# A change to a kernel

A Trainium2 kernel in raw Bass. Each change is traced through the code before it is run; then its result is given, and at the end why.

## The inputs

From the reference program:

~~~python
kernel_name = 'mk_seq_postln_d2_jaxref_r4_39dff5'
~~~

The reference program's inputs, by name, type and shape:

~~~text
L0_attn_x: float32 [2, 2048, 256]
L0_attn_wq: float32 [256, 256]
L0_attn_wk: float32 [64, 256]
L0_attn_wv: float32 [64, 256]
L0_attn_wo: float32 [256, 256]
L0_ffn_router_w: float32 [256, 8]
L0_ffn_router_b: float32 [8]
L0_ffn_w_c_fc: float32 [8, 256, 1024]
L0_ffn_b_c_fc: float32 [8, 1, 1024]
L0_ffn_w_gate: float32 [8, 256, 1024]
L0_ffn_b_gate: float32 [8, 1, 1024]
L0_ffn_w_c_proj: float32 [8, 1024, 256]
L0_ffn_b_c_proj: float32 [8, 1, 256]
L1_attn_wq: float32 [256, 256]
L1_attn_w_down: float32 [256, 128]
L1_attn_wk_up: float32 [128, 256]
L1_attn_wv_up: float32 [128, 256]
L1_attn_wo: float32 [256, 256]
L1_ffn_wqkv: float32 [2, 256, 1536]
L1_ffn_q_scale: float32 [2, 64]
L1_ffn_k_scale: float32 [2, 64]
L1_ffn_wo: float32 [2, 512, 256]
L1_ffn_ln_g: float32 [2, 256]
L1_ffn_ln_b: float32 [2, 256]
L1_ffn_w1: float32 [2, 256, 1364]
L1_ffn_b1: float32 [2, 1364]
L1_ffn_w2: float32 [2, 682, 256]
L1_ffn_b2: float32 [2, 256]
~~~

## The kernel

This version passes the check below. Parts that the changes do not touch are left out, as marked.

~~~python
from contextlib import ExitStack
import numpy as np
import concourse.bass as bass
from concourse import mybir
F32 = mybir.dt.float32
F32R = mybir.dt.float32r
BF16 = mybir.dt.bfloat16
U32 = mybir.dt.uint32
ALU = mybir.AluOpType
ACT = mybir.ActivationFunctionType
AX = mybir.AxisListType.X
ds = bass.ds
P = 128
B, S, D = 2, 2048, 256
# ... lines 15 to 17 left out
CH = 512
CPB = S // CH
SUB = CH // P
NH, HD = 16, 16
GRP = 4
NG = NH // GRP
# ... lines 24 to 29 left out
class Semaphores:
    def __init__(self, nc):
        self.nc, self.taken, self.new = nc, [], []
# ... lines 33 to 36 left out
    def start(self):
        for s, first in self.new:
            if first:
                self.nc.gpsimd.sem_inc(s, first)
            self.taken.append(s)
        self.nc.all_engine_barrier()
        self.new = []
    def clear(self):
        self.nc.all_engine_barrier()
        self.nc.clear_and_free_semaphores(self.taken)
        self.nc.all_engine_barrier()
        self.taken = []
def wait_apart(eng, semaphore, value, fence):
    eng.wait_ge(semaphore, value + 1)
    eng.sem_inc(fence, 1)
def layer0_projections(nc, sem, xT, wqT, wkT, wvT, qh, ql, kh, kl, vs):
    NKD = NKV * HD
    STORES = 2 * KC + 2 + SUB
    with ExitStack() as ctx:
        sb = lambda n, s, t: ctx.enter_context(nc.sbuf_tensor("A_" + n, s, t))
# ... lines 57 to 69 left out
        fence = sem("A_fence")
# ... lines 71 to 75 left out
        def _(pool):
            for w, src in ((wq, wqT), (wk, wkT), (wv, wvT)):
                pool.dma_start(w[:], src.rearrange("(kc p) n -> p kc n", p=P)).then_inc(w_in, 16)
            with pool.Fori(0, TOK // CH // 2) as pair:
                for u in range(2):
                    wait_apart(pool, x_used, pair * 2 + u + 1, fence)
                    pool.dma_start(x[:, u], xT_v[:, :, ds(pair * (2 * CH) + u * CH, CH)]).then_inc(x_in[u], 16)
        @block.tensor
        def _(pe):
            pe.sem_inc(x_used, 2)
# ... lines 86 to 120 left out
        def _(dve):
            dve.sem_inc(banks_used, 2)
# ... lines 123 to 148 left out
                            sp.dma_start(vs_v[ds(b, 1), ds(col + s * P, P)].rearrange("o t g e -> (o t) g e"),
                                         v[:, u, s]).then_inc(stored[u], 16)
            for u in range(2):
                sp.wait_ge(stored[u], 16 * STORES * (TOK // CH // 2) + 1)
def attention(nc, sem, tag, nk, page, qh, ql, kh, kl, vs, ident, ot, zeros):
    R = 3 * HD
    PAR = GRP // 2
# ... lines 156 to 162 stand in the diff
    SC = 1.0 / HD ** 0.5
    steps = []
    for qc in range(NC4):
        whole, outer, middle = ([(SUB * qc + x, x * P, x * P) for x in xs] for xs in ((0,), (1, 3), (2,)))
        outer[0] = (SUB * qc + 1, P, 0)
        if qc == 0:
            steps += [(qc, parts) for parts in (whole, middle, outer)]
        else:
            for x, parts in enumerate((middle, outer, whole, None)):
                steps += [(qc, [(kb, 0, 0)]) for kb in range(qc * x, qc * (x + 1))]
                steps += [(qc, parts)] if parts else []
    NS = len(steps)
    chunk_of = [qc for qc, _ in steps]
    first = [t == 0 or chunk_of[t - 1] != chunk_of[t] for t in range(NS)]
# ... lines 177 to 192 stand in the diff
    late_of = {}
    for c in reversed(range(NC4)):
        at = close[c] + TURN_BEHIND
        late_of[c] = int(at >= len(order))
        order.insert(at % len(order), ("turn", c))
    cut = [NE * (t + AHEAD) // NS for t in range(NS + 1)]
# ... lines 199 to 215 stand in the diff
    after = [[] for _ in range(NE)]
    last_of = {c: (0, 0, 0) for c in range(NC4)}
# ... lines 218 to 227 stand in the diff
    for c in range(NC4):
        e = last_of[c][0] + 1
        after[e % NE].append(("fold", c, e // NE))
    def exists(k, back):
        return not isinstance(k, int) or 0 <= k - back < NIT
    def window(i, t):
        return [(i + e // NE, e % NE) for e in range(cut[t], cut[t + 1])]
    opening = [(0, e) for e in range(cut[0])]
    with ExitStack() as ctx:
        sb = lambda n, s, t: ctx.enter_context(nc.sbuf_tensor(tag + n, s, t))
        qs = [sb(f"qs{i}", [P, NC4, PAR, CH], F32R) for i in range(2)]
        ks = [sb(f"ks{i}", [P, NA, S], F32R) for i in range(2)]
        v = [sb(f"v{i}", [P, NQ, nk, VW], F32) for i in range(2)]
        p = sb("p", [P, PSLOTS, GRP, CH], F32)
        o = sb("o", [P, 2, CH], F32)
        mpart = sb("mpart", [P, 2, PAR, NQ, NC4 + 1], F32)
        mfold = sb("mfold", [P, 2, PAR, SUB], F32)
# ... lines 245 to 250 stand in the diff
        psc = ctx.enter_context(nc.psum_tensor(tag + "psc", [P, GRP, CH], F32))
        po = ctx.enter_context(nc.psum_tensor(tag + "po", [P, CH], F32))
        pm = [ctx.enter_context(nc.psum_tensor(f"{tag}pm{i}", [P, CH], F32)) for i in range(RING)]
        c_in, ready = sem(tag + "c_in", 0), sem(tag + "ready")
# ... lines 255 to 260 stand in the diff
        s_done, pv_done = sem(tag + "s_done"), sem(tag + "pv_done")
        e_done = [sem(f"{tag}e_done{i}") for i in range(2)]
        cleared = sem(tag + "cleared")
        zeroed, zeros_out = sem(tag + "zeroed"), sem(tag + "zeros_out")
        o_done, o_out = sem(tag + "o_done"), [sem(f"{tag}o_out{i}") for i in range(2)]
        sem.start()
        block = ctx.enter_context(nc.Block())
        def masked(t):
            return sum(2 * (kb >= SUB * qc) for qc, parts in steps[:t] for kb, _, _ in parts)
        def span(t):
            parts = steps[t][1]
            return slice(min(at for _, _, at in parts), max(at + CH - off for _, off, at in parts))
        CLEARS = masked(NS)
        LOADS = 2 * 6 + 1
# ... lines 275 to 281 left out
        def static(i, n):
            return isinstance(i, int) and i == n
        @block.gpsimd
        def _(pool):
            pool.dma_start(idf[:], ident).then_inc(c_in, 16)
            def load(i, s):
                q_rows = lambda a: a[ds(i * (GRP * HD), GRP * HD), :].rearrange("(a b e) (c t) -> b e c a t", b=2, e=HD, t=CH)
                k_rows = lambda a, u: (a[ds(i * HD, HD), :].unsqueeze(1) if nk == 1 else
                                       a[ds(i * (GRP * HD), GRP * HD), :].rearrange("(a b e) t -> b e a t", b=2, e=HD)[u])
                for u in range(2):
                    for r, (a, c) in enumerate(((qh, kh), (ql, kh), (qh, kl))):
                        rows = slice(64 * u + r * HD, 64 * u + (r + 1) * HD)
                        pool.dma_start(qs[s][rows].bitcast(F32), q_rows(a)[u]).then_inc(q_in[s], 16)
                        pool.dma_start(ks[s][rows].bitcast(F32), k_rows(c, u)).then_inc(q_in[s], 16)
                pool.dma_start(v[s][:], vs[ds(i * S, S), :].rearrange("(kb p) (h e) -> p kb h e", p=P, e=VW)
                               ).then_inc(q_in[s], 16)
            def clear(i, t):
                qc, parts = steps[t]
                for pr in range(2):
                    wait_apart(pool, e_done[pr], i * NS + t + 1, fence)
                    for kb, off, at in parts:
                        if page == 1:
                            tile = p[:, t % PSLOTS, 2 * pr:2 * pr + 2, at:at + P]
                            pool.affine_select(out=tile, in_=tile, pattern=[[0, 2], [1, P]], compare_op=ALU.is_ge,
                                               fill=0.0, base=0, channel_multiplier=-1).then_inc(cleared, 1)
                        else:
# ... lines 308 to 313 stand in the diff
                for u in range(2):
# ... lines 315 to 320 stand in the diff
                d = number[e]
                if clears is not None:
                    wait_apart(pool, cleared, clears, fence)
                wait_apart(pool, d_out, k * ND + d + 1, fence)
                tile = dm[:, d % DSLOTS]
                if page == 1:
                    pool.affine_select(out=tile, in_=tile, pattern=[[0, 2 * PAR], [-1, P]], compare_op=ALU.is_ge,
                                       fill=-3e38, base=0, channel_multiplier=1).then_inc(d_cut, 1)
                else:
                    for q in range(page, P, page):
                        last = pool.memset(tile[q - page:q, :, q:P], -3e38)
                    last.then_inc(d_cut, 1)
            def split(k, e, clears):
                for kind, c, back in after[e]:
                    if kind != "fold" or not exists(k, back):
                        continue
                    if clears is not None:
                        wait_apart(pool, cleared, clears, fence)
                    wait_apart(pool, folded, (k - back) * NC4 + c + 1, fence)
                    wait_apart(pool, mt_done, (k - back) * NC4 + c, fence)
                    parts = m[:, 0:2 * GRP * SUB].rearrange("p (b r n) -> p r b n", b=2, r=2)
                    whole = mfold[:].rearrange("p b a j -> p b (a j)")
                    pool.tensor_copy(parts[:, 0], whole).then_inc(m_hi, 1)
                    wait_apart(pool, m_hi, (k - back) * NC4 + c + 1, fence)
                    pool.tensor_tensor(parts[:, 1], whole, parts[:, 0].bitcast(F32), ALU.subtract).then_inc(m_all, 1)
                    wait_apart(pool, m_all, (k - back) * NC4 + c + 1, fence)
            for k, e in opening:
                cut_diagonal(k, e, None)
                split(k, e, None)
            def body(i, s, half):
                for t, (qc, parts) in enumerate(steps):
                    if parts[0][0] >= SUB * qc:
                        clear(i, t)
# ... lines 354 to 359 stand in the diff
            all_iterations(pool, body)
        @block.sync
        def _(sp):
            def m_row(k, e, s):
                c = number[e]
                sp.wait_ge(mr_done, (k - late[e]) * NC4 + c + 2)
                s = (s + late[e]) % 2
                for u in range(2):
                    sp.dma_start(qs[s][64 * u + R:64 * u + R + 2, c].bitcast(F32).rearrange("r a (j t) -> r (a j) t", t=P),
                                 mrow[u * GRP * SUB:(u + 1) * GRP * SUB]).then_inc(m_in, 16)
# ... lines 370 to 372 left out
            for k, e in opening:
                if ring[e][0] == "turn" and exists(k, late[e]):
                    m_row(k, e, 0)
            def body(i, s, half):
                for t, qc in enumerate(chunk_of):
                    for x in range(cut[t], cut[t + 1]):
                        k, e = i + x // NE, x % NE
                        if ring[e][0] == "turn" and exists(k, late[e]):
                            m_row(k, e, (s + x // NE) % 2)
                    if static(i, 0):
# ... lines 383 to 385 left out
                    if t and first[t - 1]:
                        if qc:
                            out(i, qc - 1)
                        elif not static(i, 0):
# ... lines 390 to 396 left out
        def _(pe):
            def free(k, e):
                for back in range(1, 2 * NE):
                    g = e - back
                    kk, n = k + g // NE, g % NE
                    if isinstance(kk, int) and kk < 0:
                        return
# ... lines 404 to 411 stand in the diff
                    pe.wait_ge(mr_done, (kk - late[n]) * NC4 + number[n] + 2)
            def event(k, e, s):
                kind, what = ring[e]
                if not exists(k, late[e]):
                    return
                t = pm[slots[e]]
                free(k, e)
# ... lines 419 to 424 stand in the diff
                    parts = [(h, q, q * P, P) for h in (u, u + 2) for q in (qb, qb + 1)]
                else:
                    qb, kc, w, heads = what
                    parts = [(h, qb, kc * CH, w) for h in heads]
                for n, (h, q, first, w) in enumerate(parts):
                    rows = slice(64 * (h % 2), 64 * (h % 2) + R)
                    last = pe.matmul(t[:, n * w:(n + 1) * w],
                                     qs[s][rows, q // SUB, h // 2, q % SUB * P:(q % SUB + 1) * P],
                                     ks[s][rows, h // 2 % NA, first:first + w], start=True, stop=True)
                last.then_inc(s_max, 1)
            def weigh(i, s, t):
# ... lines 436 to 442 left out
                for kb, off, at in parts:
                    for h in range(GRP):
                        last = pe.matmul(po[VW * h:VW * (h + 1), off:CH], v[s][:, kb, h % nk],
                                         p[:, t % PSLOTS, h, at:at + CH - off], start=first[t], stop=final[t],
                                         skip_group_check=True)
                last.then_inc(pv_done, 1)
            def body(i, s, half):
                for t, (qc, parts) in enumerate(steps):
                    if first[t]:
                        pe.wait_ge(m_in, (i * NC4 + qc + 1) * 32 + 1)
                    def some(a, z):
                        for x in range(cut[t] + a, min(cut[t] + z, cut[t + 1])):
                            nxt, e = x // NE, x % NE
                            if nxt and e == 0 and exists(i + 1, 0):
                                pe.wait_ge(q_in[1 - s], half * (16 * LOADS) + 16 * LOADS)
                            event(i + nxt, e, (s + nxt) % 2)
                    for pr in range(2):
                        pe.wait_ge(e_done[pr], i * NS + t + 1)
                        for kb, off, at in parts:
                            for h in (2 * pr, 2 * pr + 1):
                                rows = slice(64 * (h % 2), 64 * (h % 2) + R + 2)
                                score = pe.matmul(psc[:, h, at:at + CH - off],
                                                  ks[s][rows, h // 2 % NA, kb * P:(kb + 1) * P],
                                                  qs[s][rows, qc, h // 2, off:CH], start=True, stop=True)
# ... lines 467 to 470 left out
                    elif not static(i, 0):
# ... lines 472 to 474 left out
            pe.wait_ge(q_in[0], 16 * LOADS)
            for k, e in opening:
                event(k, e, 0)
            all_iterations(pe, body)
            weigh(NIT - 1, (NIT - 1) % 2, NS - 2)
            weigh(NIT - 1, (NIT - 1) % 2, NS - 1)
        @block.scalar
# ... lines 482 to 488 stand in the diff
                    act.wait_ge(s_max, k * NI + issued[e] + 2)
                    if not static(k, 0) or d >= DSLOTS:
                        act.wait_ge(d_max, k * ND + d + 2 - DSLOTS)
                    act.activation(dm[:, d % DSLOTS], pm[slots[e]][:].rearrange("p (n k) -> p n k", k=P), ACT.Copy
                                   ).then_inc(d_out, 1)
                else:
                    c = number[e]
                    act.wait_ge(mt_done, (k - late[e]) * NC4 + c + 2)
                    act.wait_ge(m_in, (k - late[e]) * (NC4 * 32) + c * 32 + 1)
                    act.activation(mrow[:], pm[slots[e]][0:2 * GRP * SUB, 0:P], ACT.Copy, scale=-1.0).then_inc(mr_done, 1)
            def copy_out(i, qc):
                act.wait_ge(pv_done, i * NS + sum(c <= qc for c in chunk_of) + 1)
                if not (static(i, 0) and qc < 2):
# ... lines 502 to 505 left out
            def body(i, s, half):
                for t, qc in enumerate(chunk_of):
                    for pr in range(2):
                        act.wait_ge(s_done, (i * NS + t) * 2 + pr + 2)
                        if not static(i, 0) or t >= PSLOTS:
                            act.wait_ge(pv_done, i * NS + t + 2 - PSLOTS)
                        act.activation(p[:, t % PSLOTS, 2 * pr:2 * pr + 2, span(t)],
                                       psc[:, 2 * pr:2 * pr + 2, span(t)],
                                       ACT.Exp, scale=SC).then_inc(e_done[pr], 1)
                    if t and first[t - 1]:
                        if qc:
                            copy_out(i, qc - 1)
                        elif not static(i, 0):
# ... lines 519 to 524 left out
        def _(dve):
            def event(k, e):
                kind, what = ring[e]
                if kind == "piece" and exists(k, 0):
                    qb, kc, w, heads = what
                    a, z = heads[0] // 2, heads[-1] // 2 + 1
                    dve.wait_ge(s_max, k * NI + issued[e] + 2)
# ... lines 532 to 537 stand in the diff
                    if kind == "reduce":
                        qb, u = ring[x][1]
                        d = number[x]
                        dve.wait_ge(d_cut, (k - back) * ND + d + 2)
                        dve.tensor_reduce(mpart[:, u, :, qb:qb + 2, NC4],
                                          dm[:, d % DSLOTS].rearrange("p (a q) k -> p a q k", q=2), AX, ALU.max
                                          ).then_inc(d_max, 1)
                    else:
                        dve.wait_ge(max_done, (k - back) * NP + last_of[x][1] + 1)
                        dve.wait_ge(d_max, (k - back) * ND + last_of[x][2] + 1)
                        dve.wait_ge(m_all, (k - back) * NC4 + x + 1)
                        dve.tensor_reduce(mfold[:].rearrange("p b a j -> p (b a) j"),
                                          mpart[:, :, :, x * SUB:(x + 1) * SUB].rearrange("p b a q k -> p (b a) q k"),
                                          AX, ALU.max).then_inc(folded, 1)
            dve.memset(mpart[:], -3e38)
# ... lines 553 to 557 left out
            def body(i, s, half):
# ... lines 559 to 565 left out
ROWS = B * CAP
# ... lines 567 to 569 left out
        self.eng, self.sem, self.per, self.n, self.base = eng, semaphore, per, 0, 0
    def start(self, i):
        self.base, self.n = i * self.per, 0
# ... lines 573 to 578 left out
def attention_output(nc, sem, tag, ot, woT, x_src, X, ident, router, xp, inverse):
    with ExitStack() as ctx:
        sb = lambda n, s, t: ctx.enter_context(nc.sbuf_tensor(tag + n, s, t))
# ... lines 582 to 601 left out
        var_done, sd_done, n_done = sem(tag + "var"), sem(tag + "sd"), sem(tag + "n_done")
        t_done, xt_done, lg_done = sem(tag + "t"), sem(tag + "xt"), sem(tag + "lg")
        x_copied, st_done, dch, fence = sem(tag + "xc"), sem(tag + "st"), sem(tag + "dch"), sem(tag + "fence")
# ... lines 605 to 633 left out
        def _(pool):
# ... lines 635 to 642 left out
            pool.sem_inc(c_ready, 1)
            def body(n, b, pair, u):
                wait_apart(pool, a_in[u], b * (CPB // 2 * 64) + pair * 64 + 63, fence)
                wait_apart(pool, mm_done, n, fence)
                pool.tensor_tensor(cx[:, u], num[:, u], den[:, u], ALU.mult).then_inc(c_ready, 1)
            chunks(pool, body)
        @block.tensor
        def _(pe):
# ... lines 651 to 659 left out
            def logits(n):
                if router:
                    pe.wait_ge(n_done, n + 2)
# ... lines 663 to 675 left out
        def _(act):
            act.wait_ge(eps_set, 2)
            def body(n, b, pair, u):
                act.wait_ge(var_done, n + 2)
                act.activation(sd[:], mv[:, :, 1], ACT.Sqrt, bias=eps[:]).then_inc(sd_done, 1)
                act.wait_ge(n_done, n + 2)
# ... lines 682 to 694 left out
        def _(dve):
# ... lines 696 to 699 left out
            def body(n, b, pair, u):
                ch.start(n)
                dve.wait_ge(mm_done, n + 2)
                for k in range(2):
                    last = dve.tensor_tensor(y[:, 2 * k:2 * k + 2], pb[k][:].rearrange("p (s c) -> p s c", c=D),
                                             X[:, ds(n * SUB + 2 * k, 2), :], ALU.add)
# ... lines 706 to 709 left out
                dve.sem_inc(fence, 1)
# ... lines 711 to 720 left out
                for s in range(SUB):
                    last = dve.tensor_scalar(xn[:, s], y[:, s], mv[:, s, 0:1], rs[:, s:s + 1], ALU.subtract, ALU.mult)
                    if s == SUB - 1:
                        last.then_inc(n_done, 1)
# ... lines 725 to 727 left out
            def keep_logits(n):
                if router:
                    dve.wait_ge(lg_done, n + 2)
                    dve.tensor_tensor(router[2][:, ds(n * SUB, SUB), :],
                                      pb[4][:, 0:SUB * E_].rearrange("p (s e) -> p s e", e=E_),
                                      rb[:].unsqueeze(1).to_broadcast([P, SUB, E_]), ALU.add).then_inc(lg_kept, 1)
# ... lines 734 to 754 left out
def route(nc, sem, LG, tri, iota8, ones, slot_s, slot_g, prob):
# ... lines 756 to 758 left out
    with ExitStack() as ctx:
        sb = lambda n, s, t: ctx.enter_context(nc.sbuf_tensor("D_" + n, s, t))
# ... lines 761 to 765 left out
        on = sb("on", [P, P], F32)
# ... lines 767 to 771 left out
        base = sb("base", [P, B, NK, QT], F32)
# ... lines 773 to 799 left out
        def _(dve):
# ... lines 801 to 827 left out
            while step < SEQ:
                dve.tensor_copy(c[:, :, 0:step], a[:, :, 0:step])
                link(dve.tensor_tensor(c[:, :, step:SEQ], a[:, :, step:SEQ], a[:, :, 0:SEQ - step], ALU.add))
                a, c, step = c, a, step * 2
            link(dve.tensor_tensor(pos[:], pc[:].rearrange("p (b s e) -> p b s e", b=B, e=E_), a[:], ALU.add))
            link(dve.tensor_tensor(c[:], pos[:], oh[:].rearrange("p b k t e -> p b (k t) e"), ALU.mult))
            link(dve.tensor_reduce(pf[:].rearrange("p b k t -> p b (k t)"), c[:], AX, ALU.add))
            for b in range(B):
                for k in range(NK):
                    last = dve.tensor_scalar(base[:, b, k], ixf[:, k, b * QT:(b + 1) * QT], float(ROWS),
                                             float(b * CAP - 1), ALU.mult, ALU.add)
            link(last)
            link(dve.tensor_scalar(of[:], pf[:], float(CAP), float(E_ * ROWS), ALU.is_gt, ALU.mult))
            link(dve.tensor_scalar(g[:], pf[:], float(CAP), None, ALU.min))
            link(dve.tensor_tensor(of[:], of[:], pf[:], ALU.add))
            dve.tensor_tensor(slot_s[:], of[:], base[:], ALU.add)
            dve.tensor_tensor(slot_g[:], g[:], base[:], ALU.add)
            dve.wait_ge(e2_done, 2)
            link(dve.tensor_scalar(den[:], e2[:], 1.0, None, ALU.add))
            link(dve.reciprocal(prob[:, 0], den[:]))
            link(dve.tensor_tensor(prob[:, 1], e2[:], prob[:, 0], ALU.mult))
# ... lines 849 to 851 left out
def experts(nc, sem, X, slot_s, ein, eout, wfc, bfc, wgate, bgate, wproj, bproj, ident):
# ... lines 853 to 859 left out
    with ExitStack() as ctx:
        sb = lambda n, s, t: ctx.enter_context(nc.sbuf_tensor("E_" + n, s, t))
# ... lines 862 to 885 left out
        o_out, fence = sem("E_out"), sem("E_fence")
# ... lines 887 to 890 left out
        def _(pool):
# ... lines 892 to 898 left out
            def load_rows(e, s):
                rows = e * ROWS
                pool.dma_start(xin[:, s, 0:XT - 1], ein[ds(rows, (XT - 1) * P), :].rearrange("(t p) c -> p t c", p=P)
                               ).then_inc(x_in[s], 16)
                pool.dma_start(xin[0:LAST, s, XT - 1], ein[ds(rows + (XT - 1) * P, LAST), :]).then_inc(x_in[s], 16)
# ... lines 904 to 912 left out
            def following(e, s):
                wait_apart(pool, plo_done, e * WG, fence)
# ... lines 915 to 930 left out
        def number(pair, s, c):
            return pair * (2 * NCH) + s * NCH + c
        @block.tensor
        def _(pe):
            pe.wait_ge(c_in, 16)
            def turn(pair, s, c):
# ... lines 937 to 939 left out
                pe.wait_ge(xt_done, number(pair, s, c) + 1)
# ... lines 941 to 946 left out
            def body(pair, s, c, nxt):
                q, (t, k) = number(pair, s, c), chunks[c]
                w = width(t, k)
                pe.wait_ge(xt_done, q + 2)
                for ht in range(HT):
# ... lines 952 to 954 left out
                    for i, bank in enumerate((pH, pG)):
                        for kc in range(KC):
                            for j, (pw, px) in enumerate(PARTS):
# ... lines 958 to 960 left out
                if nxt:
                    turn(*nxt)
# ... lines 963 to 965 left out
                for ht in range(HT):
                    pe.wait_ge(a_done, q * HT + ht + 4)
                    for j in range(k):
                        r = min(P, ROWS - (t + j) * P)
                        for i, (pa, pw) in enumerate(PARTS):
# ... lines 971 to 975 left out
            every(pe, turn, body)
        @block.scalar
        def _(act):
            def rows_hi(pair, s, c):
                q, w = number(pair, s, c), width(*chunks[c])
# ... lines 981 to 990 left out
            def body(pair, s, c, nxt):
                q, w = number(pair, s, c), width(*chunks[c])
                if c == 0:
                    act.wait_ge(w_in[s], pair * (16 * W_LOADS) + 16 * W_LOADS)
                    act.wait_ge(hg_done, q * HT + 1)
                    for g in range(WG):
                        cols = slice(g * WC, (g + 1) * WC)
                        act.activation(wfg_p[0][:, :, :, cols], wfg[:, :, :, cols], ACT.Copy).then_inc(whi_done, 1)
                for ht in range(HT):
# ... lines 1000 to 1006 left out
                    if c == 0 and ht < WG:
                        part = slice(ht * (HT // WG), (ht + 1) * (HT // WG))
# ... lines 1009 to 1014 left out
        def _(dve):
            for s in (z_done, a_done, s_done):
                dve.sem_inc(s, 2)
            def rows_lo(pair, s, c):
                q, w = number(pair, s, c), width(*chunks[c])
# ... lines 1020 to 1028 left out
            def body(pair, s, c, nxt):
                q, (t, k) = number(pair, s, c), chunks[c]
                e, w = pair * 2 + s, width(t, k)
                if c == 0:
                    for g in range(WG):
                        cols = slice(g * WC, (g + 1) * WC)
# ... lines 1035 to 1037 left out
                for ht in range(HT):
                    dve.wait_ge(hs_done, q * HT + ht + 2)
                    dve.wait_ge(s_done, q * HT + ht + 2)
                    dve.scalar_tensor_tensor(z[:, ht % 2, 0:w], pG[ht % 2][:, 0:w], bg[:, s, ht:ht + 1],
                                             hs[:, ht % 2, 0:w], ALU.add, ALU.mult).then_inc(z_done, 1)
                    if ht:
                        low(q, ht - 1, w)
                    if c == 0 and ht < WG:
                        part = slice(ht * (HT // WG), (ht + 1) * (HT // WG))
# ... lines 1047 to 1054 left out
                for j in range(k):
                    r = min(P, ROWS - (t + j) * P)
                    last = dve.tensor_tensor(ob[0:r, j], pO[j // 2][0:r, j % 2 * D:(j % 2 + 1) * D], bp[0:r, s], ALU.add)
# ... lines 1058 to 1060 left out
        def _(sp):
            sp.dma_start(idf[:], ident).then_inc(c_in, 16)
            with sp.Fori(0, E_) as e:
                for c, (t, k) in enumerate(chunks):
                    w = width(t, k)
                    sp.wait_ge(o_done, e * NCH + c + 2)
                    rows = e * ROWS + t * P
                    whole = k if w == k * P else k - 1
                    sp.dma_start(eout[ds(rows, whole * P), :].rearrange("(t p) c -> p t c", p=P), ob[:, 0:whole]
                                 ).then_inc(o_out, 16)
                    if whole < k:
                        sp.dma_start(eout[ds(rows + whole * P, LAST), :], ob[0:LAST, whole]).then_inc(o_out, 16)
            sp.wait_ge(o_out, 16 * (NCH + 1) * E_ + 1)
def combine_and_project(nc, sem, X, eout, slot_g, prob, cos, sin, wq, wqs, wdown, wk, wks, wv, ident,
# ... lines 1075 to 1079 left out
    with ExitStack() as ctx:
        sb = lambda n, s, t: ctx.enter_context(nc.sbuf_tensor("F_" + n, s, t))
# ... lines 1082 to 1092 left out
        wt = {n: sb("w" + n, [P, KC, D], F32) for n in ("q", "qs")}
        wd = sb("wd", [P, KC, LAT], F32)
        wkt = {n: sb("w" + n, [LAT, D], F32) for n in ("k", "ks", "v")}
# ... lines 1096 to 1105 left out
        var_done, sd_done, n_done, x_copied = sem("F_var"), sem("F_sd"), sem("F_n"), sem("F_xc")
        t_done, xt_done, l_done, lat_done = sem("F_t"), sem("F_xt"), sem("F_l"), sem("F_lat")
        r_mm, r_read, r_done, hi_done, lo_done = sem("F_rmm"), sem("F_rr"), sem("F_r"), sem("F_hi"), sem("F_lo")
        v_mm, v_done, stored, fence = sem("F_vmm"), sem("F_v"), sem("F_st"), sem("F_fence")
# ... lines 1110 to 1134 left out
        def _(pe):
            pe.wait_ge(c_in, 16 * 9)
            def turn(n):
                pe.wait_ge(n_done, n + 2)
# ... lines 1139 to 1143 left out
            def body(n, b, c, nxt):
# ... lines 1145 to 1149 left out
                for j in range(RJ):
# ... lines 1151 to 1154 left out
                    for i, name in enumerate(("q", "qs") if j < KC else ("k", "ks")):
# ... lines 1156 to 1163 left out
                if nxt is not None:
                    turn(nxt)
# ... lines 1166 to 1169 left out
            skewed(pe, turn, body)
        @block.scalar
        def _(act):
            act.wait_ge(eps_set, 3)
            def deviation(n):
                act.wait_ge(var_done, n + 2)
                act.activation(sd[:], mv[:, :, 1], ACT.Sqrt, bias=eps[:]).then_inc(sd_done, 1)
                act.wait_ge(n_done, n + 2)
# ... lines 1178 to 1188 left out
            def body(n, b, c, nxt):
# ... lines 1190 to 1195 left out
                for j in range(RJ):
                    act.wait_ge(r_done, n * RJ + j + 2)
# ... lines 1198 to 1207 left out
        def _(dve):
            ch, cj = Chain(dve, nch, 2 * SUB + 2 + SUB - 1), Chain(dve, jch, RJ)
            dve.wait_ge(c_in, 16 * 9)
            dve.sem_inc(r_read, 2)
            def first(n):
# ... lines 1213 to 1215 left out
                for s in range(SUB):
                    tile = n * SUB + s
                    t0 = Y[:, ds(tile, 1), 0, :].rearrange("p o c -> p (o c)")
                    ch.link(dve.scalar_tensor_tensor(y[:, s], t0, prob[:, 0, ds(tile, 1)],
                                                     X[:, ds(tile, 1), :].rearrange("p o c -> p (o c)"),
                                                     ALU.mult, ALU.add))
                for s in range(SUB):
                    tile = n * SUB + s
                    t0 = Y[:, ds(tile, 1), 1, :].rearrange("p o c -> p (o c)")
                    ch.link(dve.scalar_tensor_tensor(y[:, s], t0, prob[:, 1, ds(tile, 1)], y[:, s],
                                                     ALU.mult, ALU.add))
# ... lines 1227 to 1229 left out
                dve.sem_inc(fence, 1)
# ... lines 1231 to 1237 left out
                for s in range(SUB):
                    last = dve.tensor_scalar(xn[:, s], y[:, s], mv[:, s, 0:1], rs[:, s:s + 1], ALU.subtract, ALU.mult)
                    if s == SUB - 1:
                        last.then_inc(n_done, 1)
# ... lines 1242 to 1244 left out
            def body(n, b, c, nxt):
# ... lines 1246 to 1248 left out
                for j in range(RJ):
                    dve.wait_ge(r_mm, n * RJ + j + 2)
                    main, swap = pb[3 + 2 * (j % 2)], pb[4 + 2 * (j % 2)]
                    dve.tensor_tensor(t1[:], main[:], co[:, ds(c * CH, CH)], ALU.mult)
                    last = dve.tensor_tensor(t2[:], swap[:], si[:, ds(c * CH, CH)], ALU.mult)
                    last.then_inc(r_read, 1)
                    dve.wait_ge(r_read, n * RJ + j + 4)
                    dve.tensor_tensor(r[:, j % 2], t1[:], t2[:], ALU.add).then_inc(r_done, 1)
# ... lines 1257 to 1259 left out
                dve.sem_inc(lo_done, 1)
# ... lines 1261 to 1264 left out
        def _(sp):
            sp.dma_start(idf[:], ident).then_inc(c_in, 16)
            for n, src in (("q", wq), ("qs", wqs)):
                sp.dma_start(wt[n][:], src.rearrange("(kc p) n -> p kc n", p=P)).then_inc(c_in, 16)
            sp.dma_start(wd[:], wdown.rearrange("(kc p) n -> p kc n", p=P)).then_inc(c_in, 16)
            for n, src in (("k", wk), ("ks", wks), ("v", wv)):
# ... lines 1271 to 1286 left out
LH, LD = 8, 64
INNER = LH * LD
WIN = S // P
# ... lines 1290 to 1301 left out
def local_projections(nc, sem, tag, xp, wqkv, tab, scales, ident, qT, kT, ve):
# ... lines 1303 to 1306 left out
    with ExitStack() as ctx:
        sb = lambda n, s, t: ctx.enter_context(nc.sbuf_tensor(tag + n, s, t))
# ... lines 1309 to 1317 left out
        R = sb("R", [P, 2, WIN, LD], F32)
# ... lines 1319 to 1338 left out
        t1_done, t2_done, r_done = sem(tag + "t1"), sem(tag + "t2", 2), sem(tag + "r")
# ... lines 1340 to 1393 left out
        def _(pe):
# ... lines 1395 to 1401 left out
            def project(b, w_, q, u):
# ... lines 1403 to 1406 left out
                for j in range(3):
                    for kc in range(KC):
                        for i, (x_, y_) in enumerate(((hhi, whi), (hhi, wlo), (hlo, whi))):
# ... lines 1410 to 1415 left out
            def turn(b, w_, q, u):
                n = w_ + b * WIN
                pe.wait_ge(r_done, n + 2)
# ... lines 1419 to 1447 left out
        def _(act):
# ... lines 1449 to 1467 left out
            def turn(b, w_, q, u):
# ... lines 1469 to 1495 left out
        def _(pool):
# ... lines 1497 to 1503 left out
            def rotate(b, w_, u):
# ... lines 1505 to 1513 left out
                pool.tensor_tensor(t1[:, u], t1[:, u], t2[:, u], ALU.add).then_inc(r_done, 1)
# ... lines 1515 to 1519 left out
        def _(dve):
# ... lines 1521 to 1532 left out
            def rotate(b, w_, u):
# ... lines 1534 to 1536 left out
                dve.tensor_tensor(
                    t1[:, u], qn[:, u],
                    A[:, :, ds(w_, 1), :].to_broadcast([P, 2, LH, LD]), ALU.mult).then_inc(t1_done, 1)
# ... lines 1540 to 1542 left out
            def normalise(b, w_, u):
# ... lines 1544 to 1551 left out
                dve.tensor_tensor(qn[:, u].rearrange("p j h e -> p (j h) e"),
                                  pqk[u][:].rearrange("p j (h e) -> p (j h) e", e=LD),
                                  rn[:, u].unsqueeze(2).to_broadcast([P, NB, LD]), ALU.mult).then_inc(qn_done, 1)
# ... lines 1555 to 1581 left out
def local_attention(nc, sem, tag, qT, kT, ve, wo, masks, ident_bf, ident, X, xp):
# ... lines 1583 to 1585 left out
    with ExitStack() as ctx:
        sb = lambda n, s, t: ctx.enter_context(nc.sbuf_tensor(tag + n, s, t))
# ... lines 1588 to 1609 left out
        e_done, r_done, p_done = [sem(f"{tag}e{j}") for j in range(2)], sem(tag + "r"), [sem(f"{tag}p{j}") for j in range(2)]
        t_done, te_done, o_mm = sem(tag + "t"), [sem(f"{tag}te{i}") for i in range(2)], sem(tag + "omm")
        ct_done, w_mm, x_done = sem(tag + "ct"), sem(tag + "wmm"), sem(tag + "x")
        fence = sem(tag + "fence")
# ... lines 1614 to 1627 left out
        def half(t, j):
            return t[:, HB * j:HB * (j + 1)]
        @block.gpsimd
        def _(pool):
# ... lines 1632 to 1634 left out
            def normalise(n, u):
                for j in range(2):
                    wait_apart(pool, r_done, n * 2 + j + 1, fence)
# ... lines 1638 to 1641 left out
            def store(n, b, win, u):
                wait_apart(pool, x_done, n + 1, fence)
# ... lines 1644 to 1669 left out
        def _(pe):
            pe.sem_inc(o_mm, 1)
            pe.sem_inc(s_done[1], 1)
# ... lines 1673 to 1685 left out
            def turn(r, n, u):
# ... lines 1687 to 1749 left out
        def _(dve):
            def maxima(n, u):
                for j in range(2):
                    dve.wait_ge(s_done[j], n + j + 2)
                    dve.tensor_reduce(half(mx[:, u], j), half(pS, j), AX, ALU.max).then_inc(m_done, 1)
                    dve.wait_ge(m_done, n * 2 + j + 2)
                    dve.tensor_scalar(half(nm[:, u], j), half(mx[:, u], j), -8.0, None, ALU.mult).then_inc(nm_done, 1)
            def invert(n, u, j):
                dve.wait_ge(e_done[j], n + 2)
                dve.reciprocal(half(rc[:, u], j), half(su[:, u], j)).then_inc(r_done, 1)
# ... lines 1760 to 1788 left out
def gated_unit(nc, sem, tag, xp, lng, lnb, w1, b1a, b1g, w2, b2, ident, X, xp_out, xp_first, out):
    NCK = TOK // CH
    final = out is not None
    with ExitStack() as ctx:
        sb = lambda n, s, t: ctx.enter_context(nc.sbuf_tensor(tag + n, s, t))
# ... lines 1794 to 1830 left out
        st_done, var, sdd, rs_done, n_done = sem(tag + "st"), sem(tag + "var"), sem(tag + "sdd"), sem(tag + "rs"), sem(tag + "n", 2)
# ... lines 1832 to 1836 left out
        eps_set, fence, x_free = sem(tag + "eps"), sem(tag + "fence"), sem(tag + "xf", 2)
# ... lines 1838 to 1850 left out
        def rows(j):
# ... lines 1852 to 1855 left out
        def _(pool):
            pool.memset(eps[:], EPS).then_inc(eps_set, 1)
            def load(n):
                wait_apart(pool, n_done, n, fence)
# ... lines 1860 to 1864 left out
            def load_first(n):
                wait_apart(pool, x_free, n, fence)
# ... lines 1867 to 1896 left out
        def _(pe):
            pe.wait_ge(id_in, 16)
            def turn(n):
                pe.wait_ge(n_done, n + 3)
# ... lines 1901 to 2010 left out
        def _(dve):
# ... lines 2012 to 2014 left out
            def stats(n, m, u):
# ... lines 2016 to 2019 left out
                dve.sem_inc(fence, 1)
# ... lines 2021 to 2023 left out
            def norm(n, u):
# ... lines 2025 to 2029 left out
                last.then_inc(n_done, 1)
# ... lines 2031 to 2045 left out
            def add_first(n, m, u):
                dve.wait_ge(y_done, n + 2)
                dve.wait_ge(x0_in[u], m * 16 + 16)
                dve.tensor_tensor(y2[:, u], y2[:, u], x0[:, u], ALU.add).then_inc(x_free, 1)
            def stats_out(n, u):
# ... lines 2051 to 2054 left out
                dve.sem_inc(fence, 1)
# ... lines 2056 to 2065 left out
            def body(n, m, u, prev, nxt):
                for j in range(FT):
# ... lines 2068 to 2071 left out
                    dve.scalar_tensor_tensor(hidf[0:r, j % 2], pA[j % 2][0:r, :], ba[0:r, j:j + 1], gl[0:r, j % 2],
                                             ALU.add, ALU.mult).then_inc(hid_done, 1)
# ... lines 2074 to 2123 left out
def build(nc, d, out):
    with ExitStack() as ctx:
        sem = Semaphores(nc)
# ... lines 2127 to 2157 left out
        attention(nc, sem, "G_", GRP, PAGE, qh1, ql1, kh1, kl1, vs1, d["ident"], ot, [])
# ... lines 2159 to 2168 left out
def shape_constants():
# ... lines 2170 to 2178 left out
    before = np.where(i[None, :] < i[:, None], NEG, 0.0)
# ... lines 2180 to 2183 left out
    pair = i % HD // 2
# ... lines 2185 to 2187 left out
    half = np.arange(0, LD, 2, dtype=np.float32)
    freq = np.arange(S, dtype=np.float32)[:, None] * (1.0 / 10000.0 ** (half / LD)).astype(np.float32)[None, :]
    freq = np.concatenate([freq, freq], -1)
    base = (half + np.float32(0.4 * LD)) / np.float32(1.4 * LD)
# ... lines 2192 to 2240 left out
~~~

## The check

Each version is built for the chip and then run in the instruction-level simulator with its race detector on. The run must end, and the outputs must be finite and agree with the reference within bounds. A version can fail by a data race, a semaphore race, a deadlock, NaN or inf, wrong values, a read of memory that it has not written, or a refusal by the build. The simulator fills memory that was never written with NaN and refuses most reads of bytes that still belong to an earlier tile. The race detector takes semaphore waits and drains, with what follows from them, as order. Queue order serves between TensorE's matmuls and transposes, except in the row-tile case below; on another engine it does not order a compute instruction's write after an earlier compute instruction's read, whatever the distance. It also counts as data races, when nothing orders them, two engines on one PSUM bank and 32-partition quadrant, reads included; two matmuls from different row tiles of one tiling mode into one bank and quadrant; and two Pool instructions in which different Q7 cores both read or both write the same 16 partitions, the cores being counted from each operand's start partition. A wait on an engine's compute instruction covers its earlier compute instructions. Most reads of SBUF or PSUM bytes last written under another tensor's name are refused, padding included.

## Change 1, to the kernel above

~~~diff
--- before.py
+++ after.py
@@ -156,7 +156,8 @@
     NA = max(1, nk // 2)
     RING = 3
     AHEAD = 20
-    DSLOTS, PSLOTS = 4, 4
+    DSLOTS, PSLOTS, RSLOTS = 4, 4, 4
+    PAIRED, NEGATE_AT = range(2), 3 * SUB
     REDUCE_BEHIND, TURN_BEHIND = 6, 12
     NQ = S // P
     NC4 = S // CH
@@ -177,16 +178,19 @@
     final = [t == NS - 1 or chunk_of[t + 1] != chunk_of[t] for t in range(NS)]
     order, close = [], {}
     for qb in range(NQ):
-        off = []
+        off, joined = [], PAIRED if qb // SUB >= 2 else ()
         for kc in range(qb // SUB):
-            off += [("piece", (qb, kc, CH, [h])) for h in range(GRP)]
+            off += [("piece", (qb, kc, CH, [h])) for h in range(GRP) if kc >= 2 or h not in joined]
         rest = qb % SUB * P
         if rest > CH // 2:
             off += [("piece", (qb, qb // SUB, rest, [h])) for h in range(GRP)]
         elif rest:
             off += [("piece", (qb, qb // SUB, rest, [u, u + 2])) for u in range(2)]
+        off += [("pair", (qb, 0, CH, [h])) for h in joined]
+        for x, h in reversed(list(enumerate(joined))):
+            off.insert(2 * x, ("diff", (qb, h)))
         if qb % 2 == 0:
-            off = [("diag", (qb, 0))] + off[:2] + [("diag", (qb, 1))] + off[2:]
+            off = [("diag", (qb, 0))] + off[:3] + [("diag", (qb, 1))] + off[3:]
         order += off
         close[qb // SUB] = len(order) - 1
     NE = len(order) + NC4
@@ -199,17 +203,24 @@
     ring = [None] * NE
     for t in range(NS):
         held = [order[e % NE] for e in range(cut[t], cut[t + 1])]
-        held = [x for x in held if x[0] == "piece"] + [x for x in held if x[0] != "piece"]
+        taken = [x[0] in ("piece", "pair") for x in held]
+        held = [x for x, y in zip(held, taken) if y] + [x for x, y in zip(held, taken) if not y]
         for x, e in zip(held, range(cut[t], cut[t + 1])):
             ring[e % NE] = x
     late = [late_of[x[1]] if x[0] == "turn" else 0 for x in ring]
-    number, count = [], {"piece": 0, "diag": 0, "turn": 0}
-    for kind, what in ring:
+    number, count, rest_of, pair_at = [], {"piece": 0, "diag": 0, "diff": 0, "turn": 0}, {}, {}
+    for e, (kind, what) in enumerate(ring):
+        kind = "piece" if kind == "pair" else kind
         number.append(what if kind == "turn" else count[kind])
         count[kind] += 1
-    NP, ND = count["piece"], count["diag"]
+        if kind == "diff":
+            rest_of[what] = number[e]
+    for e, (kind, what) in enumerate(ring):
+        if kind == "pair":
+            pair_at[rest_of[what[0], what[3][0]]] = number[e]
+    NP, ND, NF = count["piece"], count["diag"], count["diff"]
     issued = [sum(x[0] != "turn" for x in ring[:e]) for e in range(NE)]
-    NI = NP + ND
+    NI = NP + ND + NF
     slots = [e % RING for e in range(NE)]
     if NE % RING == 1:
         slots[-1] = 1
@@ -218,10 +229,10 @@
     for e, (kind, what) in enumerate(ring):
         if kind == "diag":
             after[(e + REDUCE_BEHIND) % NE].append(("reduce", e, (e + REDUCE_BEHIND) // NE))
-        if kind != "turn":
+        if kind not in ("turn", "diff"):
             c = what[0] // SUB
             ready_at, pieces_done, diags_done = last_of[c]
-            if kind == "piece":
+            if kind != "diag":
                 last_of[c] = (max(ready_at, e), number[e] + 1, diags_done)
             else:
                 last_of[c] = (max(ready_at, e + REDUCE_BEHIND), pieces_done, number[e] + 1)
@@ -245,6 +256,8 @@
         m = sb("m", [P, P], F32R)
         mrow = sb("mrow", [2 * GRP * SUB, P], F32)
         dm = sb("dm", [P, DSLOTS, PAR * 2, P], F32)
+        rest = sb("rest", [P, RSLOTS, CH], F32)
+        nks = sb("nks", [P, 2, CH], F32R)
         one = sb("one", [2, CH], F32)
         z = sb("z", [P, ZW], F32)
         idf = sb("idf", [P, P], F32)
@@ -255,6 +268,7 @@
         q_in = [sem(f"{tag}q_in{i}", 0) for i in range(2)]
         s_max, max_done = sem(tag + "s_max"), sem(tag + "max_done")
         d_out, d_cut, d_max = sem(tag + "d_out"), sem(tag + "d_cut"), sem(tag + "d_max")
+        r_done, n_done = sem(tag + "r_done"), sem(tag + "n_done")
         folded, m_hi, m_all = sem(tag + "folded"), sem(tag + "m_hi"), sem(tag + "m_all")
         mt_done, mr_done, m_in = sem(tag + "mt_done"), sem(tag + "mr_done"), sem(tag + "m_in")
         fence = sem(tag + "fence")
@@ -308,6 +322,14 @@
                             for k in range(page, P, page):
                                 last = pool.memset(p[k:k + page, t % PSLOTS, 2 * pr:2 * pr + 2, at:at + k], 0.0)
                             last.then_inc(cleared, 1)
+            def negate(i, s, landed):
+                pool.wait_ge(q_in[s], landed)
+                pool.sem_inc(fence, 1)
+                for u in range(2):
+                    rows = slice(64 * u, 64 * u + R)
+                    pool.tensor_scalar(nks[rows, s], ks[s][rows, 0, 0:CH].bitcast(F32), -1.0, None, ALU.mult
+                                       ).then_inc(n_done, 1)
+                    wait_apart(pool, n_done, i * 2 + u + 1, fence)
             load(0, 0)
             pool.wait_ge(ready, 2)
             for s in range(2):
@@ -315,6 +337,7 @@
                     pool.dma_start(ks[s][64 * u + R:64 * u + R + 2].bitcast(F32).rearrange("r a (c t) -> r (a c) t", t=CH),
                                    one[:].unsqueeze(1).to_broadcast([2, NA * NC4, CH])).then_inc(c_in, 16)
             load(1, 1)
+            negate(0, 0, 16 * LOADS)
             def cut_diagonal(k, e, clears):
                 if ring[e][0] != "diag" or not exists(k, 0):
                     return
@@ -354,6 +377,8 @@
                     if t == SUB and not isinstance(i, int):
                         wait_apart(pool, pv_done, i * NS, fence)
                         load(i + 1, 1 - s)
+                    if t == NEGATE_AT and exists(i + 1, 0):
+                        negate(i + 1, 1 - s, half * (16 * LOADS) + 16 * LOADS)
                     for k, e in window(i, t):
                         cut_diagonal(k, e, i * CLEARS + masked(t + 1))
                         split(k, e, i * CLEARS + masked(t + 1))
@@ -404,8 +429,10 @@
                     if slots[n] == slots[e] and exists(kk, late[n]):
                         break
                 kind = ring[n][0]
-                if kind == "piece":
+                if kind in ("piece", "pair"):
                     pe.wait_ge(max_done, kk * NP + number[n] + 2)
+                elif kind == "diff":
+                    pe.wait_ge(r_done, kk * NF + number[n] + 2)
                 elif kind == "diag":
                     pe.wait_ge(d_out, kk * ND + number[n] + 2)
                 else:
@@ -419,6 +446,15 @@
                 if kind == "turn":
                     pe.wait_ge(m_all, (k - late[e]) * NC4 + what + 2)
                     pe.transpose(t[:, 0:P], m[:].bitcast(F32), idf[:]).then_inc(mt_done, 1)
+                    return
+                if kind == "diff":
+                    qb, h = what
+                    rows = slice(64 * (h % 2), 64 * (h % 2) + R)
+                    q = qs[s][rows, qb // SUB, h // 2, qb % SUB * P:(qb % SUB + 1) * P]
+                    if number[e] == 0:
+                        pe.wait_ge(n_done, k * 2 + 3)
+                    pe.matmul(t[:], q, ks[s][rows, 0, CH:2 * CH], start=True, stop=False)
+                    pe.matmul(t[:], q, nks[rows, s], start=False, stop=True).then_inc(s_max, 1)
                     return
                 if kind == "diag":
                     qb, u = what
@@ -482,7 +518,16 @@
         def _(act):
             def evict(k, e):
                 kind = ring[e][0]
-                if kind == "piece" or not exists(k, late[e]):
+                if kind in ("piece", "pair") or not exists(k, late[e]):
+                    return
+                if kind == "diff":
+                    d = number[e]
+                    act.wait_ge(s_max, k * NI + issued[e] + 2)
+                    if d >= RSLOTS:
+                        act.wait_ge(max_done, k * NP + pair_at[d - RSLOTS] + 2)
+                    elif not static(k, 0):
+                        act.wait_ge(max_done, (k - 1) * NP + pair_at[d - RSLOTS + NF] + 2)
+                    act.activation(rest[:, d % RSLOTS], pm[slots[e]][:], ACT.Relu).then_inc(r_done, 1)
                     return
                 if kind == "diag":
                     d = number[e]
@@ -532,6 +577,14 @@
                     dve.tensor_reduce(mpart[:, heads[0] % 2, a:z, qb, kc],
                                       pm[slots[e]][:, 0:len(heads) * w].rearrange("p (h k) -> p h k", k=w),
                                       AX, ALU.max).then_inc(max_done, 1)
+                if kind == "pair" and exists(k, 0):
+                    qb, kc, w, (h,) = what
+                    d = rest_of[qb, h]
+                    dve.wait_ge(s_max, k * NI + issued[e] + 2)
+                    dve.wait_ge(r_done, k * NF + d + 2)
+                    dve.sem_inc(fence, 1)
+                    dve.tensor_tensor_reduce(rest[:, d % RSLOTS], pm[slots[e]][:], rest[:, d % RSLOTS], 1.0, -3e38,
+                                             ALU.add, ALU.max, mpart[:, h % 2, h // 2, qb, kc:kc + 1]).then_inc(max_done, 1)
                 for kind, x, back in after[e]:
                     if not exists(k, back):
                         continue
~~~

### Trace

1. The hunks in order.
 - Constants: adds `RSLOTS` = 4, `PAIRED` = heads 0 and 1, `NEGATE_AT` = 12.
 - Order: for qb >= 8, heads 0 and 1 lose their kc 0 and kc 1 pieces and gain one `diff` and one `pair` each. The second diag moves from `off[:2]` to `off[:3]`.
 - Ring sort and numbering: pairs count as pieces, diffs get `NF`, and the maps `rest_of` and `pair_at` appear.
 - `last_of`: skips diffs.
 - Buffers: `rest` [P,4,512] F32 and `nks` [P,2,512] F32R. Semaphores: `r_done`, `n_done`.
 - Pool: `negate`, called before the opening and at t = 12.
 - PE: `free` and `event` learn diff and pair. ACT: Relu eviction. DVE: `tensor_tensor_reduce` on pairs.

2. Arithmetic. The diff bank holds q·k1 - q·k0, since `nks` is -k0 and the two matmuls accumulate. Relu gives max(k1-k0, 0), and the pair adds q·k0, giving max(q·k0, q·k1). Its maximum goes to `mpart[:, h % 2, h // 2, qb, 0]`. Column kc = 1 for heads 0 and 1 is never written for qb >= 8. Does the fold read garbage there? `dve.memset(mpart[:], -3e38)` fills it, so it is neutral. Heads 0 and 1 both use k index `h // 2 % NA` = 0, which matches `ks[s][rows, 0, ...]`. Rounding in the maximum only shifts the softmax offset slightly.

3. Counting. NI must equal the PE increments of `s_max`. Chunk 0 has 12 events and chunk 1 has 28. qb 8 to 11 have 10, 10, 12, 12 = 44, and qb 12 to 15 have 14, 14, 16, 16 = 60. That is 144, plus 4 turns gives NE = 148. NF = 16. A diff increments `s_max` once, on its second matmul, and a pair once. `issued` counts both kinds. NE % 3 = 1, so `slots[-1]` = 1 applies and `free` searches by slot.

4. Can the sort put a diff behind its own pair? Windows have 4 or 5 events and the sort moves pieces and pairs forward. The shortest distance is qb 8: `D0 A B D1 C D P0 P1`, with D1 to P1 four apart. A five-wide window starting at D1 would reverse them. Insertions: T3 at 11, T2 at 95, T1 at 51, T0 at 23. Original index 40 lands at 42, so qb 8 occupies diag 42, D0 43, A 44, B 45, diag 46, D1 47, C 48, D 49, P0 50, P1 51, with T1 at 52. NS = 3+7+11+15 = 36, and the cuts are floor(148n/36): 41, 45, 49, 53. D1 lies in [45,49) and both pairs in [49,53). After sorting, D0 is at 44, D1 at 48, P0 at 50, P1 at 51. Other qb have at least six between diff and pair, more than a window, so every diff precedes its pair, in an earlier window.

5. Is there a stall cycle in PSUM slots? ACT evicts diags and diffs, and a PE event at window position 3 waits for position 0. Position 0 is a piece or pair after sorting (windows with only one or no piece or pair do not occur around the diffs). A pair at position 0 needs `r_done` of a diff in an earlier window. The placement of evictions within an ACT step and of `some` within a PE step is in left-out lines. The dependencies printed here point only to earlier ring positions.

6. Slot reuse of `rest`. Diff d waits `max_done` for `pair_at[d - 4]`, that is, two qb earlier. For d < 4 and k >= 1 it waits for `(k - 1) * NP + pair_at[d + 12]`, whose slot (d+12)%4 = d agrees. `max_done` starts at 1, so piece n finishing gives n+2, equal to the wait. DVE reads `rest` after `r_done` >= k*16 + d + 2. The in-place output finishes before `max_done` rises, so the next Relu write is ordered after both read and write.

7. PSUM reuse. `free` waits `r_done` for a diff and `max_done` for a pair, so neither a matmul nor a different row tile enters the bank early. The diff's two matmuls share one row tile (rows 64*(h%2), 48 rows) and one bank, with `start=True` then `start=False`. The Trainium skill's PSUM page says the first clears the bank's bits over the written quadrants and the next adds. Nothing else writes that bank between them, since PE is in order.

8. `nks` producer. Opening: `negate(0, 0, 208)` waits 13 loads × 16 = 208, then writes rows 0..47 and 64..111, exactly what the diffs read. `n_done` goes 1, 2, 3, and PE waits `k * 2 + 3` = 3 at diff number 0, ahead of every other diff of k. Pool's own waits are 2 and 3, both met. For k = 1 the values are 4 and 5, and PE waits 5.

9. Is the middle `negate(i + 1, 1 - s)` at t = 12 too early for old readers of `nks[1 - s]`? Those are diffs of k = i-1. PE issues them before the score matmuls of iteration i, and Pool's `clear` at t = 10 (the first masked step of chunk 2) waits on `e_done` of a step of iteration i, which follows PE scores of i. So they are ordered. Too late for new readers? cut[16] = 148, so events of i+1 begin at t = 16 on PE, and Pool does not wait for them at t = 12. The load was issued at t = 4, or before the loop for i = 0. `half * 208 + 208` is PE's own expression for `q_in[1 - s]`. At the last iteration `exists(i + 1, 0)` is false.

10. Does a later load overwrite `ks` while Pool reads it? The last `wait_apart(pool, n_done, ...)` in `negate` closes the read before Pool issues any further DMA. Both operands start on the same partition, so Q7 cores are alike for each region, and waits separate the two halves.

11. `mpart` write after the fold's read in DVE order: the pair waits on `s_max` of an event that PE issued after the turn for that chunk, which waited `m_all`, which follows `folded`. For chunk 3 the late turn sits near ring index 11, well before its next pieces. The fold waits `max_done` through `last_of`, which includes pairs.

12. Diag spacing. `off[:3]` moves a diag by one; diag d waits for the reduce of d-4, two even qb earlier, at distance 6 from it. No inversion.

13. Legality. DVE takes one PSUM and one SBUF input, both starting at partition 0. The accumulator target is [P,1] F32 in SBUF. Pool touches only SBUF, and its F32R output resembles the write to `m`. Relu reads PSUM on ACT, and the Trainium skill's ScalarE page says every table set carries relu. Argument order of `tensor_tensor_reduce` (scale 1.0, seed -3e38, add, max) reads sensibly, although its signature is not printed. PSUM banks stay 4+1+3 = 8. SBUF grows 8 + 4 = 12 KiB on roughly 130 KiB of printed buffers plus `z` and outer residents not shown.

14. Names: the integer `rest` is last used before the tile `rest` is bound, and `h`, `q`, `d` are local to each closure. The `fence` increments from DVE meet no printed wait.

15. Weighing. No fault was found. The riskiest access is the in-place DVE combine in `rest`, closed by `r_done` before it and `max_done` through `pair_at` after it. The tightest ordering is D1 before P1 of qb 8, closed by the cut at 49. What remains is the unseen `some` and eviction placement and the builder's view of the new instruction. The forecast is a pass.

Verdict before the run: it passes the check (chance of passing: 77 in 100).

### Result

The version passed the check. It also gave the right result on a Trainium2 chip.

## Why change 1 passed

A near version failed with a data race:

~~~text
RaceCondition: Serialization hazard (Pool instruction with Q7 core 0 reading SBUF partitions 64-79 then Pool instruction with Q7 core 4 reading SBUF partitions 64-79): the earlier instruction is Pool instruction #49 and engine Pool is only synchronized with Pool instructions through #15 when the current instruction issues; two Q7 cores both reading, or both writing, the same 16 SBUF partitions at the same time can corrupt data and hang the Pool engine (seen on trn2 hardware). Make the Pool engine wait for the earlier instruction's completion before it issues the current one.
Earlier instruction:
[cut]
~~~

From that version to this one:

~~~diff
--- before.py
+++ after.py
@@ -328,6 +328,7 @@
                 for u in range(2):
                     rows = slice(64 * u, 64 * u + R)
-                    last = pool.tensor_scalar(nks[rows, s], ks[s][rows, 0, 0:CH].bitcast(F32), -1.0, None, ALU.mult)
-                last.then_inc(n_done, 1)
+                    pool.tensor_scalar(nks[rows, s], ks[s][rows, 0, 0:CH].bitcast(F32), -1.0, None, ALU.mult
+                                       ).then_inc(n_done, 1)
+                    wait_apart(pool, n_done, i * 2 + u + 1, fence)
             load(0, 0)
             pool.wait_ge(ready, 2)
@@ -452,5 +453,5 @@
                     q = qs[s][rows, qb // SUB, h // 2, qb % SUB * P:(qb % SUB + 1) * P]
                     if number[e] == 0:
-                        pe.wait_ge(n_done, k + 2)
+                        pe.wait_ge(n_done, k * 2 + 3)
                     pe.matmul(t[:], q, ks[s][rows, 0, CH:2 * CH], start=True, stop=False)
                     pe.matmul(t[:], q, nks[rows, s], start=False, stop=True).then_inc(s_max, 1)
@@ -582,4 +583,5 @@
                     dve.wait_ge(s_max, k * NI + issued[e] + 2)
                     dve.wait_ge(r_done, k * NF + d + 2)
+                    dve.sem_inc(fence, 1)
                     dve.tensor_tensor_reduce(rest[:, d % RSLOTS], pm[slots[e]][:], rest[:, d % RSLOTS], 1.0, -3e38,
                                              ALU.add, ALU.max, mpart[:, h % 2, h // 2, qb, kc:kc + 1]).then_inc(max_done, 1)
~~~

The easiest place to break is `negate`. Its second half reads `ks` and writes `nks` from partition 64, so Q7 core 0 serves partitions 64-79. A Pool instruction starting at partition 0 over all 128 serves those same partitions with core 4. The deciding rule comes from the message and the check's text: two cores must not both read, or both write, the same 16 partitions unless a Pool wait or an explicit drain covers the earlier instruction.

In this version each half increments `n_done`, and `wait_apart(pool, n_done, i * 2 + u + 1, fence)` follows it. For i = 0 the waits are for 2 and then 3, so the partition-64 half is complete before Pool goes on. PE asks for the same total with `k * 2 + 3`.

The near version put one `last.then_inc(n_done, 1)` after both halves and had no Pool wait behind it. Its message names core 0 and then core 4, both reading partitions 64-79, with Pool synchronised only through #15 while the earlier instruction was #49. That earlier one is likely the u = 1 half. The later one is likely a full-height Pool read such as `affine_select` in `cut_diagonal` or the `tensor_copy` in `split`; the message as printed does not name it. The `d_out` wait in `cut_diagonal` orders Pool behind ACT's work, and for the first four diags of k = 0, which PE issues before its `n_done` wait at diff number 0, that work does not follow `negate`.

The trace in hindsight. Steps 8 and 10 decide it. They find Pool's own waits of 2 and 3 and say waits separate the halves. Step 10 compares cores only inside `negate`, though, and never sets the partition-64 half against the next Pool instruction starting at 0, which is the hazard the near version met.

Step 9 is false in "`clear` at t = 10 (the first masked step of chunk 2)". Chunk 2 starts with kb 0 and 1 at t = 10 and 11, and `middle` comes at t = 12. `clear(i, 12)` still precedes `negate` in the body, so the order holds.

Step 5 rested on left-out lines. Step 13 took the argument order of `tensor_tensor_reduce` and the space on trust. The pass settles both for this version.

To carry over. When a change adds Pool compute on a slice starting at a partition other than 0, count the Q7 cores from that start and look for a Pool wait or an explicit drain between it and any Pool instruction, earlier or later, in which different cores also read, or also write, the same 16 partitions from another start.
